# A change to a kernel

A Trainium2 kernel in raw Bass. Each change is traced through the code before it is run; then its result is given, and at the end why.

## The inputs

The reference program's inputs, by name, type and shape:

~~~text
x: float32 [8, 100, 256]
ctx_1024: float32 [8, 361, 256]
mask_Bx1x1xS2_bf1: bool [8, 1, 1, 361]
g_xattn: float32 [2]
g_ffn: float32 [2]
L0_xattn_Wq: float32 [256, 1024]
L0_xattn_Wkv: float32 [256, 2048]
L0_xattn_Wout: float32 [1024, 256]
L0_xattn_bout: float32 [256]
L0_ffn_w_ln1: float32 [256]
L0_ffn_Wq: float32 [256, 1024]
L0_ffn_Wkva: float32 [256, 64]
L0_ffn_Wkvb: float32 [32, 512]
L0_ffn_Wo: float32 [1024, 256]
L0_ffn_w_ln2: float32 [256]
L0_ffn_Wgate: float32 [256, 8]
L0_ffn_expert_bias: float32 [8]
L0_ffn_Wg: float32 [8, 256, 128]
L0_ffn_Wu: float32 [8, 256, 128]
L0_ffn_Wd: float32 [8, 128, 256]
L0_ffn_sWg: float32 [1, 256, 128]
L0_ffn_sWu: float32 [1, 256, 128]
L0_ffn_sWd: float32 [1, 128, 256]
L1_xattn_w_q: float32 [256, 256]
L1_xattn_b_q: float32 [256]
L1_xattn_w_k: float32 [256, 256]
L1_xattn_b_k: float32 [256]
L1_xattn_w_v: float32 [256, 256]
L1_xattn_b_v: float32 [256]
L1_xattn_w_o: float32 [256, 256]
L1_xattn_b_o: float32 [256]
L1_ffn_centroid: float32 [8, 256]
L1_ffn_Wg: float32 [8, 256, 684]
L1_ffn_bg: float32 [8, 684]
L1_ffn_W1: float32 [8, 256, 684]
L1_ffn_b1: float32 [8, 684]
L1_ffn_W2: float32 [8, 684, 256]
L1_ffn_b2: float32 [8, 256]
~~~

## The kernel

This version passes the check below. Parts that the changes do not touch are left out, as marked.

~~~python
from contextlib import ExitStack
import numpy as np
import concourse.bass as bass
from concourse import mybir
F32 = mybir.dt.float32
F32R = mybir.dt.float32r
U8 = mybir.dt.uint8
ALU = mybir.AluOpType
ACT = mybir.ActivationFunctionType
AX_X = mybir.AxisListType.X
B, S, D = 8, 100, 256
KV = 361
T = B * S
P = 128
KD = D // P
HALF = T // 2
HB = HALF // S
H0, DH0 = 16, 64
TI0 = H0 * DH0 // P
NC = -(-KV // S)
NOPE = ROPE = LAT = 32
H1, DH1 = 16, 16
# ... lines 23 to 26 left out
CH = 121
CHS = [CH, CH, KV - 2 * CH]
NEG = -1.0e30
EPS = 1e-5
THETA = 100000.0
def program(nc, t):
    with ExitStack() as ctx:
        base = {}
        def sb(name, shape, dt=F32):
            base[name] = nc.sbuf_base
            return ctx.enter_context(nc.sbuf_tensor(name, shape, dt))
        def part(name, shape, region, at):
            return nc.alloc_sbuf_tensor_at(name, shape, F32R, offset=base[region] + 4 * at)
        X = sb("X", [P, KD, T])
        Y = sb("Y", [P, KD, T])
        XC = sb("XC", [P, KD, T])
        SQ = sb("SQ", [P, KD, T])
        STD = sb("STD", [P, 2, HALF])
        CTX = sb("CTX", [P, 3, KD, KV])
        RQ = sb("RQ", [P, 6400])
        RO = sb("RO", [P, 6400])
        RW = sb("RW", [P, 12640])
        RB = sb("RB", [P, 11400])
        WK = sb("WK", [P, 6, 400])
        IDN = sb("IDN", [P, P])
        AVG = sb("AVG", [P, P])
        HS = sb("HS", [P, TI0 * H0])
        CS = sb("CS", [P, 2, S])
        CM = sb("CM", [S, S])
        PAR = sb("PAR", [P, 8])
        RANK = sb("RANK", [S, 8])
        ONES = sb("ONES", [P, S])
        COLS = sb("COLS", [P, 16])
        G4 = sb("G4", [P, 4])
        TG = sb("TG", [P, 4])
        GB = sb("GB", [P, 4])
        SM0 = sb("SM0", [H0, 6, S])
        RT = sb("RT", [S, 14, B * 8])
        RTC = sb("RTC", [S, 8, B])
        WT8 = sb("WT8", [8, T])
        EB = sb("EB", [S, 8])
        B2E = sb("B2E", [E1, D])
        SM1 = sb("SM1", [S, 3, 6])
        PS = ctx.enter_context(nc.psum_tensor("PS", [P, 8, 512], F32))
        def cut(region, at, n, parts=P):
            return region[0:parts, at:at + n]
        WQ0 = cut(RW, 0, 2048).rearrange("p (k c) -> p k c", k=KD)
        WKV0 = cut(RW, 2048, 4096).rearrange("p (k c) -> p k c", k=KD)
        WOUT0 = cut(RW, 6144, 2048).rearrange("p (t c) -> p t c", t=TI0)
        PROD = cut(RW, 8192, 1200).rearrange("p (s c) -> p s c", s=3)
        VSB = cut(RW, 9392, 1200).rearrange("p (s c) -> p s c", s=3)
        PV = cut(RW, 10592, 800).rearrange("p (s c) -> p s c", s=2)
        SE = cut(RW, 11392, 1200, H0).rearrange("p (s c) -> p s c", s=3)
        SPREAD = SQ[:, :, :].rearrange("p k c -> p (k c)")[0:H0, 0:TI0 * P].rearrange("p (t c) -> p t c", t=TI0)
        QT0 = cut(RQ, 0, TI0 * T).rearrange("p (t c) -> p t c", t=TI0)
        OT0 = cut(RO, 0, TI0 * T).rearrange("p (t c) -> p t c", t=TI0)
        WQT = cut(RB, 0, 2048).rearrange("p (t c) -> p t c", t=8)
        GKV = cut(RB, 2048, 1024).rearrange("p (t c) -> p t c", t=8)
        WKVA = cut(RB, 3072, 256).rearrange("p (k c) -> p k c", k=KD)
        WQA = cut(RB, 3328, 2048).rearrange("p (k c) -> p k c", k=KD)
        BDV = cut(RB, 5376, 512).rearrange("p (t c) -> p t c", t=4)
        WO0 = cut(RB, 5888, 1024).rearrange("p (t c) -> p t c", t=4)
        WOA = cut(RB, 6912, 1024).rearrange("p (t c) -> p t c", t=4)
        CK = cut(RB, 7936, 800)
        CK2 = cut(RB, 8736, 800)
        PT0 = cut(RB, 9536, 1600, S).rearrange("p (s c) -> p s c", s=2)
        LT = cut(RB, 11136, 256, S).rearrange("p (b c) -> p b c", b=B)
        QP = QT0
        UT = cut(RO, 0, 3200).rearrange("p (t c) -> p t c", t=4)
        SMB = cut(RO, 3200, 1600, S).rearrange("p (s c) -> p s c", s=2)
        PB = cut(RO, 4800, 1600, S).rearrange("p (s c) -> p s c", s=2)
# ... lines 98 to 101 left out
        W1A = cut(RW, 6928, 2048).rearrange("p (w k c) -> p w k c", w=4, k=KD)
        MK8 = cut(RW, 8976, 722, S)
        MKB = cut(RW, 9698, 2888, S).rearrange("p (b c) -> p b c", b=B)
        QC = cut(RQ, 0, 1600).rearrange("p (m c) -> p m c", m=KD)
        VP = cut(RQ, 1600, 3072, CH).rearrange("p (s a c d) -> p s a c d", s=2, a=2, c=3)
        KT = cut(RQ, 4672, 1444).rearrange("p (s m c) -> p s m c", s=2, m=KD)
        QX = cut(RO, 0, 3200).rearrange("p (s m a c) -> p s m a c", s=2, m=KD, a=8)
        SMK = cut(RO, 3200, 4 * KV, S).rearrange("p (s c) -> p s c", s=4)
        OT1 = cut(RO, 4672, 1600).rearrange("p (t c) -> p t c", t=KD)
        PC = cut(RB, 8544, 5 * 3 * CH, S).rearrange("p (s c) -> p s c", s=5)
        PTC = cut(RB, 8544 + 5 * 3 * CH, 900, CH).rearrange("p (s c) -> p s c", s=3)
        WEB = cut(RQ, 0, E1 * T).rearrange("p (e c) -> p e c", e=E1)
        RING = RB[:, 0:2 * (4 * HID1 + HT1 * D)].rearrange("p (s c) -> p s c", s=2)
        BIAS1 = cut(RW, 0, 2 * E1 * HT1, HW1)
        CENT = cut(RW, 96, 16).rearrange("p (k c) -> p k c", k=KD)
        CENT2 = cut(RW, 112, 16).rearrange("p (k c) -> p k c", k=KD)
        CENTSQ = cut(RW, 128, 16).rearrange("p (k c) -> p k c", k=KD)
        EXPERT = 4 * HID1 + HT1 * D
        RINGH = part("RINGH", [P, 2, EXPERT], "RW", 192)
        RINGL = part("RINGL", [P, 2, EXPERT], "RB", 0)
        XH = part("XH", [P, KD, T], "RO", 0)
        XL = part("XL", [P, KD, T], "RO", KD * T)
        HTH = part("HTH", [P, 3, HALF], "RO", 2 * KD * T)
        HTL = part("HTL", [P, 3, HALF], "RO", 2 * KD * T + 3 * HALF)
        SIL = WK[:, 0:3, :]
        HT = WK[:, 3:6, :]
        QS = WK[:, 0:3, :]
        SH = WK[:, 3:6, :]
        names = """ld_x ld_const ld_cols ld_wq0 ld_wkv0 ld_wout0 ld_g ld_ctx0 ld_ctx1 ld_ctx2 ld_b ld_b2
            ld_moe0 ld_c ld_mask ld_d ld_ring0 ld_ring1 st_out
            init tails spread chained gates gate_bias
            n_mean n_xc n_sq n_var n_ln n_rstd n_out
            a_q a_qsb a_k a_prod a_sim a_smx a_sub a_exp a_p a_pb a_v a_vsb a_pv a_red a_out a_osb a_x
            b_wa b_wasb b_ck b_cksb b_cks b_ckr b_lt b_ltsb b_q b_qsb b_qs b_qr b_s b_sm b_exp b_p b_t b_tsb b_u b_usb
            b_o b_y
            r_in r_log r_logx r_exp r_w r_t r_tsb r_wb r_wbsb r_sqx
            m_g m_u m_sil m_h m_hw m_hi m_lo m_d m_x x_hi x_lo w_hi w_lo
            c_q c_qv c_qx c_k c_ksb c_v c_vsb c_s c_max c_exp c_rec c_p c_t c_tsb c_o c_osb c_out c_outsb c_x c_mask""".split()
        sem = {n: ctx.enter_context(nc.semaphore(n)) for n in names}
        def wait(eng, name, n):
            if n > 0:
                eng.wait_ge(sem[name], n)
        def sig(ins, name, n=1):
            ins.then_inc(sem[name], n)
        def half(n):
            return slice(n * HALF, (n + 1) * HALF)
        def tok(b):
            return slice(b * S, (b + 1) * S)
        NORM = [(X, XC, "layer"), (X, Y, "layer"), (Y, XC, 0), (Y, XC, 2), (X, XC, "layer"), (X, XC, "layer")]
        LAYER = {0: 0, 1: 1, 4: 2, 5: 3}
        SOURCE = [("ld_x", lambda n: 16), ("a_x", lambda n: 2 * n + 2), ("n_out", lambda n: 2 + n + 1),
# ... lines 153 to 157 left out
        def ring(e):
            return expert(RING[:, e % 2, :])
        def expert(r):
            return (r[:, 0:2 * HID1].rearrange("p (k c) -> p k c", k=KD),
                    r[:, 2 * HID1:4 * HID1].rearrange("p (k c) -> p k c", k=KD),
                    r[0:HW1, 4 * HID1:4 * HID1 + HT1 * D].rearrange("p (m c) -> p m c", m=HT1))
        def tile_of(r, m, down):
            if down:
                return expert(r)[2][:, m, :]
            return r[:, 0:4 * HID1].rearrange("p (w c) -> p w c", w=4)[:, :, m * HW1:(m + 1) * HW1]
        SPLIT = HT1
        HEADS1 = [(ti, par, j) for ti in range(KD) for par in range(2) for j in range(4)]
        PIECES = [3, 5, 7, 9]
        TURN, MIX = 3, 5
        block = ctx.enter_context(nc.Block())
        @block.sync
        def _(sp):
            def load(dst, src, name):
                sig(sp.dma_start(dst, src), name, 16)
            load(X[:, :, :], t["xT"], "ld_x")
            for dst, name in ((IDN, "ident"), (AVG, "avg"), (HS, "headsum"), (CS, "rope"), (CM, "causal"),
                              (PAR, "parity"), (RANK, "rank"), (ONES, "ones")):
                load(dst[:, :] if len(dst.shape) == 2 else dst[:, :, :], t[name], "ld_const")
            load(WQ0, t["WQ0"], "ld_wq0")
            def load_ctx(i):
                b = i % B
                if i >= 3:
                    j = i - 3
                    if j < B:
                        wait(sp, "a_v", TI0 * (j + 1))
                    else:
                        wait(sp, "c_v", 2 * (j - B + 1))
                load(CTX[:, i % 3, :, :], t["ctxT"][:, b, :, :], f"ld_ctx{i % 3}")
            load(COLS[:, :], t["cols"], "ld_cols")
            load(G4[:, :], t["gates"].partition_broadcast(P), "ld_cols")
            load(EB[:, :], t["ebias"].partition_broadcast(S), "ld_cols")
            load(B2E[:, :], t["b2"], "ld_cols")
            load_ctx(0)
            load(WKV0, t["WKV0"], "ld_wkv0")
            load_ctx(1)
            load_ctx(2)
            load(WOUT0, t["WOUT0"], "ld_wout0")
            for dst, name in ((WQT, "WQT"), (GKV, "GKV"), (WKVA, "WKVA"), (BDV, "BDV"), (WO0, "WO0")):
                load(dst, t[name], "ld_b")
            for b in range(3, B):
                load_ctx(b)
            wait(sp, "a_out", 4)
            wait(sp, "a_red", TI0 * B)
            for dst, name in ((WG0, "WG0"), (WU0, "WU0"), (WD0, "WD0"), (WGT0, "WGT0")):
                load(dst, t[name], "ld_moe0")
            load(W1A, t["W1A"], "ld_c")
            load(MK8.bitcast(U8), t["mask"].partition_broadcast(S), "ld_mask")
            for i in range(B, B + 3):
                load_ctx(i)
            def load_expert(e):
                g, u, d = ring(e)
                if e >= 2:
                    wait(sp, "m_d", N0 + 2 * HT1 * (e - 1))
                load(g, t["WG1"][e], f"ld_ring{e % 2}")
                load(u, t["WU1"][e], f"ld_ring{e % 2}")
                load(d, t["WD1"][e], f"ld_ring{e % 2}")
            wait(sp, "b_o", 4)
            wait(sp, "b_usb", 2 * B)
            load_expert(0)
            load_expert(1)
            for i in range(B + 3, 2 * B):
                load_ctx(i)
            wait(sp, "m_d", N0)
            load(BIAS1, t["bias1"], "ld_d")
            load(CENT, t["centT"], "ld_d")
            for e in range(2, E1):
                load_expert(e)
            wait(sp, "m_x", 8)
            load_out = sp.dma_start(t["outT"], X[:, :, :])
            sig(load_out, "st_out", 16)
            wait(sp, "st_out", 16)
        @block.tensor
        def _(pe):
            def mm(out, lhsT, rhs, start, stop):
                return pe.matmul(out, lhsT, rhs, start=start, stop=stop)
            def norm(i):
# ... lines 239 to 245 left out
                for n in range(2):
                    wait(pe, "n_sq", 2 * i + n + 1)
                    for k in range(KD):
                        m = mm(PS[:, 4 + n, 0:HALF], AVG[:, :], SQ[:, k, half(n)], k == 0, k == KD - 1)
                    sig(m, "n_var")
            wait(pe, "ld_const", 16 * 8)
            norm(0)
            wait(pe, "ld_wq0", 16)
            for i in range(2 * TI0):
                ti, n = divmod(i, 2)
                wait(pe, "n_out", n + 1)
                wait(pe, "a_qsb", i - 1)
                for k in range(KD):
                    m = mm(PS[:, 4 + i % 2, 0:HALF], WQ0[:, k, ti * P:(ti + 1) * P], XC[:, k, half(n)], k == 0, k == 1)
                sig(m, "a_q")
            wait(pe, "ld_wkv0", 16)
            wait(pe, "a_qsb", 2 * TI0)
            wait(pe, "tails", 1)
            def sim(b, ti):
                i = TI0 * b + ti
                wait(pe, "a_prod", i + 1)
                wait(pe, "a_sub", b - 1)
                sig(mm(PS[0:H0, 2 + b % 2, 0:KV], HS[:, ti * H0:(ti + 1) * H0], PROD[:, i % 3, 0:KV],
                       ti == 0, ti == TI0 - 1), "a_sim")
            def keys(b):
                wait(pe, f"ld_ctx{b % 3}", 16 * (b // 3 + 1))
                for ti in range(TI0):
                    i = TI0 * b + ti
                    wait(pe, "a_prod", i - 1)
                    for k in range(KD):
                        m = mm(PS[:, i % 2, 0:KV], WKV0[:, k, ti * P:(ti + 1) * P], CTX[:, b % 3, k, :], k == 0, k == 1)
                    sig(m, "a_k")
                    if i:
                        sim((i - 1) // TI0, (i - 1) % TI0)
            def values(b):
                wait(pe, "a_p", b + 1)
                wait(pe, "spread", 1)
                for ti in range(TI0):
                    i = TI0 * b + ti
                    wait(pe, "a_pv", i - 1)
                    sig(mm(PS[:, 6 + i % 2, 0:KV], SPREAD[:, ti, :], SE[:, 1 + b % 2, 0:KV], True, True), "a_pb")
                    wait(pe, "a_vsb", i - 1)
                    for k in range(KD):
                        m = mm(PS[:, 4 + i % 2, 0:KV], WKV0[:, k, (TI0 + ti) * P:(TI0 + ti + 1) * P],
                               CTX[:, b % 3, k, :], k == 0, k == 1)
                    sig(m, "a_v")
            for b in range(B):
                keys(b)
                if b:
                    values(b - 1)
            sim(B - 1, TI0 - 1)
            values(B - 1)
            wait(pe, "ld_wout0", 16)
            wait(pe, "a_red", TI0 * B)
            for n in range(2):
                for mo in range(KD):
                    for ti in range(TI0):
                        m = mm(PS[:, 2 * n + mo, 0:HALF], WOUT0[:, ti, mo * P:(mo + 1) * P], OT0[:, ti, half(n)],
                               ti == 0, ti == TI0 - 1)
                    sig(m, "a_out")
            wait(pe, "ld_b", 16 * 5)
            for i in range(4):
# ... lines 308 to 320 left out
            for n in range(2):
                wait(pe, "n_out", 4 + n + 1)
                wait(pe, "a_osb", 4)
                for k in range(KD):
                    m = mm(PS[:, n, 0:HALF], WKVA[:, k, :], XC[:, k, half(n)], k == 0, k == 1)
# ... lines 326 to 350 left out
            def turn(i):
                wait(pe, "b_p", i + 1)
                for q in range(2):
                    wait(pe, "b_tsb", 2 * i + q - 1)
                    for x in range(4):
                        m = pe.transpose(PS[0:S, 4 + q, x * S:(x + 1) * S], PB[:, i % 2, (4 * q + x) * S:(4 * q + x + 1) * S],
                                         IDN[0:S, 0:S])
                    sig(m, "b_t")
            def mix(i):
                b, g = divmod(i, 2)
                wait(pe, "b_tsb", 2 * i + 2)
                wait(pe, "b_usb", i - 1)
                for j in range(4):
                    at = (4 * (j % 2) + j // 2) * S
                    rhs = PT0[:, i % 2, at:at + 3 * S].rearrange("p (x c) -> p x c", c=S)[:, 0:3:2, :]
                    m = mm(PS[32 * j:32 * j + 32, 6 + i % 2, 0:2 * S], LT[:, b, :], rhs, True, True)
                sig(m, "b_u")
# ... lines 368 to 473 left out
            for i in range(4):
# ... lines 475 to 477 left out
                for k in range(KD):
                    m = mm(PS[:, i, 0:HALF], W1A[:, 0, k, mo * P:(mo + 1) * P], XC[:, k, half(n)], k == 0, k == 1)
                sig(m, "c_q")
            def project(b, piece):
                ci = B + b
                if piece == 0:
                    wait(pe, f"ld_ctx{ci % 3}", 16 * (ci // 3 + 1))
                    wait(pe, "c_vsb", 4 * b)
                if piece < 2:
                    wait(pe, "c_ksb", 2 * b + piece)
                    for k in range(KD):
                        m = mm(PS[:, 7, 0:KV], W1A[:, 1, k, piece * P:(piece + 1) * P], CTX[:, ci % 3, k, :], k == 0, k == 1)
                    sig(m, "c_k")
                elif piece == 2:
                    wait(pe, "c_ksb", 2 * b + 2)
                    for c in range(2):
                        for k in range(KD):
                            m = mm(PS[0:CH, 7, c * D:(c + 1) * D], CTX[:, ci % 3, k, c * CH:(c + 1) * CH],
                                   W1A[:, 2, k, :], k == 0, k == 1)
                    sig(m, "c_v")
                else:
                    wait(pe, "c_vsb", 4 * b + 2)
                    for k in range(KD):
                        m = mm(PS[0:CHS[2], 7, 0:D], CTX[:, ci % 3, k, 2 * CH:KV], W1A[:, 2, k, :], k == 0, k == 1)
                    sig(m, "c_v")
            def scores(i):
                b, h = i // 16, i % 16
                if h == 0:
                    wait(pe, "c_ksb", 2 * b + 2)
                    wait(pe, "c_qx", KD * (b + 1))
                wait(pe, "c_max", i - 3)
                sig(mm(PS[0:S, i % 4, 0:KV], QX[:, b % 2, h // 8, h % 8, :], KT[:, b % 2, h // 8, :], True, True), "c_s")
            def turn_p(i):
                wait(pe, "c_p", i + 1)
                wait(pe, "c_tsb", i - 1)
                for c in range(3):
                    m = pe.transpose(PS[0:CH, 4 + i % 2, c * S:(c + 1) * S], PC[:, i % 5, c * CH:(c + 1) * CH], IDN[0:S, 0:S])
                sig(m, "c_t")
            def mix_v(i):
                b, (ti, par, j) = i // 16, HEADS1[i % 16]
                wait(pe, "c_tsb", i + 1)
                if i % 16 == 0:
                    wait(pe, "c_vsb", 4 * b + 4)
                    wait(pe, "c_osb", b)
                for c in range(3):
                    at = ti * P + 32 * j
                    m = mm(PS[32 * j:32 * j + 32, 6, ti * S:(ti + 1) * S], VP[0:CHS[c], b % 2, par, c, at:at + 32],
                           PTC[0:CHS[c], i % 3, c * S:(c + 1) * S], par == 0 and c == 0, par == 1 and c == 2)
                sig(m, "c_o")
# ... lines 527 to 547 left out
        def _(act):
# ... lines 549 to 565 left out
            def add_bias(name, first, col, gate, done, slots):
                for i in range(4):
                    n, mo = divmod(i, 2)
                    wait(act, name, i + 1)
                    if i == 0:
                        wait(act, "gate_bias", 4)
                    sig(act.activation(slots[i], PS[:, i, 0:HALF], ACT.Identity, bias=GB[:, col + mo:col + mo + 1],
                                       scale=TG[:, gate:gate + 1]), done)
            wait(act, "ld_cols", 64)
            sig(act.activation(TG[:, :], G4[:, :], ACT.Tanh), "gates")
            act.preload_act_table_set("natural_log_exp_and_others")
            norm(0)
            for i in range(2 * TI0):
                ti, n = divmod(i, 2)
                wait(act, "a_q", i + 1)
                sig(act.activation(QT0[:, ti, half(n)], PS[:, 4 + i % 2, 0:HALF], ACT.Copy, scale=DH0 ** -0.5), "a_qsb")
            def exps(b):
                wait(act, "a_sub", b + 1)
                wait(act, "a_p", b)
                sig(act.activation(SE[:, 0, :], SE[:, 0, :], ACT.Exp), "a_exp")
            def vcopy(b):
                wait(act, "init", 1)
                for ti in range(TI0):
                    i = TI0 * b + ti
                    wait(act, "a_v", i + 1)
                    wait(act, "a_pv", i - 2)
                    sig(act.copy(VSB[:, i % 3, 0:KV], PS[:, 4 + i % 2, 0:KV]), "a_vsb")
            exps(0)
            for b in range(B - 1):
                vcopy(b)
                exps(b + 1)
            vcopy(B - 1)
            add_bias("a_out", 0, 0, 0, "a_osb", [WK[:, i, :] for i in range(4)])
            for i in range(6):
                wait(act, "b_wa", i + 1)
                if i < 4:
                    dst = WQA[:, i // 2, 512 * (i % 2):512 * (i % 2) + 512]
                    src = PS[:, 6 + i % 2, :]
                else:
                    dst = WOA[:, 2 * (i - 4):2 * (i - 4) + 2, :]
                    src = PS[:, 6 + i % 2, :].rearrange("p (t c) -> p t c", t=2)
                sig(act.copy(dst, src), "b_wasb")
            norm(1)
            norm(2)
# ... lines 610 to 613 left out
            sig(act.copy(LT, PS[0:S, 2, 0:B * LAT].rearrange("p (b c) -> p b c", b=B)), "b_ltsb")
            wait(act, "a_x", 4)
            for i in range(16):
                wait(act, "b_q", i + 1)
                wait(act, "b_qs", 2 * (i - 2))
                sig(act.copy(QS[:, i % 3, :], PS[:, 4 + i % 4, 0:HALF]), "b_qsb")
            def exp_b(i):
                wait(act, "b_sm", i + 1)
                wait(act, "b_t", 2 * (i - 1))
                sig(act.activation(PB[:, i % 2, :], SMB[:, i % 2, :], ACT.Exp, scale=0.125), "b_exp")
            def turn_b(i):
                for q in range(2):
                    wait(act, "b_t", 2 * i + q + 1)
                    wait(act, "b_u", i - 1)
                    sig(act.copy(PT0[:, i % 2, 4 * q * S:4 * (q + 1) * S], PS[0:S, 4 + q, 0:4 * S]), "b_tsb")
            def mix_b(i):
                b, g = divmod(i, 2)
                wait(act, "b_u", i + 1)
                sig(act.copy(UT[:, 2 * g:2 * g + 2, tok(b)],
                             PS[:, 6 + i % 2, 0:2 * S].rearrange("p (t c) -> p t c", t=2)), "b_usb")
# ... lines 634 to 641 left out
            def split_hi(e, m):
                wait(act, f"ld_ring{e % 2}", 48 * (e // 2 + 1))
                wait(act, "m_d", N0 + 2 * HT1 * (e - 1) if e > 1 else N0)
                if e:
                    wait(act, "c_out", 4)
                for down in range(2):
                    rows = HW1 if down else P
                    sig(act.copy(tile_of(RINGH[0:rows, e % 2, :], m, down), tile_of(RING[0:rows, e % 2, :], m, down)), "w_hi")
            def mixture(which, tiles):
                first = (0, N0)[which]
                if which == 1:
                    for n in range(2):
                        wait(act, "n_out", 10 + n + 1)
                        wait(act, "c_out", 4)
                        sig(act.copy(XH[:, :, half(n)], XC[:, :, half(n)]), "x_hi")
                    wait(act, "n_out", 12)
                    sig(act.activation(SQ[:, :, :], XC[:, :, :], ACT.Square), "r_sqx")
                    wait(act, "ld_d", 32)
                    sig(act.activation(CENTSQ, CENT, ACT.Square), "r_sqx")
                    sig(act.activation(CENT2, CENT, ACT.Copy, scale=-2.0), "r_sqx")
                    wait(act, "r_logx", 2)
                    sig(act.activation(RT[:, 0, :], RT[:, 0, :], ACT.Sqrt), "r_exp")
                wait(act, "r_logx", (1, 3)[which])
                dst = RT[:, 0, :] if which == 0 else RTC[:, 2, :]
                sig(act.activation(dst, dst, ACT.Exp), "r_exp")
                for q in range(2):
                    wait(act, "r_t", 2 * which + q + 1)
                    sig(act.copy(WT8[:, half(q)], PS[0:8, 4 + q, 0:HALF]), "r_tsb")
                for i in range(16):
                    e, n = divmod(i, 2)
                    wait(act, "r_wb", 16 * which + i + 1)
                    sig(act.copy(WEB[:, e, half(n)], PS[:, 4 + i % 4, 0:HALF]), "r_wbsb")
                for i in range(2 * len(tiles)):
                    e, m_ = tiles[i // 2]
                    w = (I0, HW1)[which]
                    wait(act, "m_g", first + i + 1)
                    wait(act, "m_h", first + i - 2)
                    col = e * HT1 + m_
                    bias = 0.0 if which == 0 else BIAS1[:, col:col + 1]
                    sig(act.activation(SIL[0:w, i % 3, :], PS[0:w, 4 + 2 * (i % 2), 0:HALF], ACT.Silu, bias=bias), "m_sil")
                    if which == 1:
                        wait(act, "m_hw", ROUTED0 + i + 1)
                        sig(act.copy(HTH[0:w, i % 3, :], HT[0:w, i % 3, :]), "m_hi")
                        if i % 12 >= SPLIT and e + 1 < E1:
                            split_hi(e + 1, i % 12 - SPLIT)
            mixture(0, TILES0)
            act.preload_act_table_set("natural_log_exp_and_others")
            norm(4)
            def copies(b, piece):
                if piece < 2:
                    wait(act, "c_k", 2 * b + piece + 1)
                    if b >= 2:
                        wait(act, "c_s", 16 * (b - 1))
# ... lines 695 to 697 left out
                if b >= 2:
                    wait(act, "c_o", 16 * (b - 1))
                wait(act, "init", 3)
                wait(act, "c_v", 2 * b + piece - 1)
                for par in range(2):
                    if piece == 2:
# ... lines 704 to 711 left out
            def exp_c(i):
                wait(act, "c_max", i + 1)
                wait(act, "c_t", i - 4)
                wait(act, "c_rec", i - 5)
                sig(act.activation(PC[:, i % 5, 0:KV], SMK[:, i % 4, :], ACT.Exp, bias=SM1[:, 0, i % 6:i % 6 + 1],
                                   scale=-1.0, accum_out=SM1[:, 1, i % 6:i % 6 + 1]), "c_exp")
            def turn_c(i):
                wait(act, "c_t", i + 1)
                wait(act, "c_o", i - 2)
                sig(act.copy(PTC[:, i % 3, :], PS[0:CH, 4 + i % 2, 0:3 * S]), "c_tsb")
            for piece in range(4):
                copies(0, piece)
            for i in range(16 * B + TURN + 1):
                if i < 16 * B:
# ... lines 726 to 728 left out
                if i % 16 in PIECES and i // 16 + 1 < B:
                    copies(i // 16 + 1, PIECES.index(i % 16))
                if i > TURN:
                    turn_c(i - TURN - 1)
            add_bias("c_out", 0, 2, 1, "c_outsb", [WK[:, i, :] for i in range(4)])
            norm(5)
            mixture(1, TILES1)
        @block.gpsimd
        def _(pool):
            sig(pool.memset(VSB, 0.0), "init")
            wait(pool, "m_x", 4)
            sig(pool.memset(PC[:, :, KV:3 * CH], 0.0), "init")
            sig(pool.memset(VP, 0.0), "init")
            wait(pool, "c_qv", 4)
            for b in range(B):
                for mo in range(KD):
                    if b >= 2:
                        wait(pool, "c_s", 16 * (b - 1))
                    q = QC[:, mo, tok(b)].unsqueeze(1).to_broadcast([P, 8, S])
                    one = PAR[:, :].unsqueeze(2).to_broadcast([P, 8, S])
                    sig(pool.tensor_tensor(QX[:, b % 2, mo, :, :], q, one, ALU.mult), "c_qx")
        @block.vector
        def _(dve):
            chain = [0]
            def link(ins):
                chain[0] += 1
                ins.then_inc(sem["chained"], 1)
                dve.wait_ge(sem["chained"], chain[0])
            def norm(i):
                src, dst, kind = NORM[i]
# ... lines 759 to 764 left out
                for n in range(2):
                    wait(dve, "n_rstd", 2 * i + n + 1)
                    if kind == "layer":
                        wait(dve, "n_xc", 2 * LAYER[i] + n + 1)
                        rstd = STD[:, n, :].unsqueeze(1).to_broadcast([P, KD, HALF])
                        sig(dve.tensor_tensor(dst[:, :, half(n)], XC[:, :, half(n)], rstd, ALU.mult), "n_out")
                    else:
                        for k in range(KD):
                            ins = dve.scalar_tensor_tensor(XC[:, k, half(n)], src[:, k, half(n)],
                                                           COLS[:, kind + k:kind + k + 1], STD[:, n, :],
                                                           ALU.mult, ALU.mult)
                        sig(ins, "n_out")
            dve.memset(PS[:, 0:2, KV:HALF], 0.0)
            dve.memset(PS[:, 6:8, KV:HALF], 0.0)
            sig(dve.memset(PS[0:H0, 2:4, KV:HALF], NEG), "tails")
            wait(dve, "gates", 1)
            wait(dve, "ld_cols", 64)
            for i in range(4):
                gate, col = i // 2, (4, 12)[i // 2] + i % 2
                sig(dve.tensor_tensor(GB[:, i:i + 1], COLS[:, col:col + 1], TG[:, gate:gate + 1], ALU.mult), "gate_bias")
            wait(dve, "ld_const", 16 * 8)
            wait(dve, "ld_x", 16)
            norm(0)
            wait(dve, "n_var", 2)
            sig(dve.tensor_copy(SPREAD.rearrange("p t (a d) -> p (t a) d", d=DH0),
                                IDN[0:H0, 0:H0].unsqueeze(2).to_broadcast([H0, H0, DH0])), "spread")
            wait(dve, "a_qsb", 2 * TI0)
            def products(b, tis):
                for ti in tis:
                    i = TI0 * b + ti
                    wait(dve, "a_k", i + 1)
                    wait(dve, "a_sim", i - 2)
                    q = QT0[:, ti, tok(b)].unsqueeze(1).to_broadcast([P, NC, S])
                    k = PS[:, i % 2, 0:HALF].rearrange("p (c i) -> p c i", c=NC)
                    out = PROD[:, i % 3, :].rearrange("p (c i) -> p c i", c=NC)
                    sig(dve.tensor_tensor(out, k, q, ALU.mult), "a_prod")
            def softmax_a(b):
                wait(dve, "a_sim", TI0 * (b + 1))
                s = PS[0:H0, 2 + b % 2, 0:HALF]
                link(dve.tensor_reduce(SM0[:, 0, :], s.rearrange("p (c i) -> p i c", c=NC), AX_X, ALU.max))
                top = SM0[:, 0, :].unsqueeze(1).to_broadcast([H0, NC, S])
                e = SE[:, 0, :].rearrange("p (c i) -> p c i", c=NC)
                wait(dve, "a_p", b)
                sig(dve.tensor_tensor(e, s.rearrange("p (c i) -> p c i", c=NC), top, ALU.subtract), "a_sub")
                wait(dve, "a_exp", b + 1)
                link(dve.tensor_reduce(SM0[:, 1, :], SE[:, 0, :].rearrange("p (c i) -> p i c", c=NC), AX_X, ALU.add))
                link(dve.reciprocal(SM0[:, 2, :], SM0[:, 1, :]))
                wait(dve, "a_pb", TI0 * (b - 1))
                inv = SM0[:, 2, :].unsqueeze(1).to_broadcast([H0, NC, S])
                sig(dve.tensor_tensor(SE[:, 1 + b % 2, :].rearrange("p (c i) -> p c i", c=NC), e, inv, ALU.mult), "a_p")
            def weigh(b):
                for ti in range(TI0):
                    i = TI0 * b + ti
                    wait(dve, "a_pb", i + 1)
                    wait(dve, "a_vsb", i + 1)
                    wait(dve, "a_red", i - 1)
                    if i == 0:
                        wait(dve, "init", 1)
                    sig(dve.tensor_tensor(PV[:, i % 2, :], PS[:, 6 + i % 2, 0:HALF], VSB[:, i % 3, :], ALU.mult), "a_pv")
                    wait(dve, "a_pv", i + 1)
                    sig(dve.tensor_reduce(OT0[:, ti, tok(b)], PV[:, i % 2, :].rearrange("p (c i) -> p i c", c=NC),
                                          AX_X, ALU.add), "a_red")
            for b in range(B):
                products(b, range(0, 2))
                if b:
                    softmax_a(b - 1)
                products(b, range(2, TI0))
                if b:
                    weigh(b - 1)
            softmax_a(B - 1)
            weigh(B - 1)
            def add_to_x(name, done):
                for i in range(4):
                    n, mo = divmod(i, 2)
                    wait(dve, name, i + 1)
                    sig(dve.tensor_tensor(X[:, mo, half(n)], X[:, mo, half(n)], WK[:, i, :], ALU.add), done)
            add_to_x("a_osb", "a_x")
            norm(1)
            wait(dve, "n_out", 4)
            norm(2)
            for n in range(2):
                wait(dve, "b_cks", n + 1)
                co = CS[:, 0, :].unsqueeze(1).to_broadcast([P, HB, S])
                si = CS[:, 1, :].unsqueeze(1).to_broadcast([P, HB, S])
                v = lambda a: a.rearrange("p (b i) -> p b i", b=HB)
                link(dve.stream_shuffle(CK2[:, half(n)], CK[:, half(n)], [q ^ 1 for q in range(32)]))
# ... lines 851 to 886 left out
                def v(i):
                    return RT[:, i, :].rearrange("p (b e) -> p b e", b=B)
                def wide(a):
                    return a.unsqueeze(2).to_broadcast([S, B, 8])
# ... lines 891 to 924 left out
            def split_lo(e, m):
                for down in range(2):
                    rows = HW1 if down else P
                    wait(dve, "w_hi", 2 * (HT1 * e + m) + down + 1)
                    raw = tile_of(RING[0:rows, e % 2, :], m, down)
                    hi = tile_of(RINGH[0:rows, e % 2, :], m, down)
                    sig(dve.tensor_tensor(tile_of(RINGL[0:rows, e % 2, :], m, down), raw, hi, ALU.subtract), "w_lo")
            def hidden_lo(i):
                wait(dve, "m_hi", i + 1)
                h = [a[0:HW1, i % 3, :] for a in (HTL, HT, HTH)]
                sig(dve.tensor_tensor(h[0], h[1], h[2], ALU.subtract), "m_lo")
            def mixture(which, tiles):
                if which:
                    for n in range(2):
                        wait(dve, "x_hi", n + 1)
                        sig(dve.tensor_tensor(XL[:, :, half(n)], XC[:, :, half(n)], XH[:, :, half(n)], ALU.subtract), "x_lo")
                router(which)
                first, fw = (0, N0)[which], (0, ROUTED0)[which]
                w = (I0, HW1)[which]
                for i in range(2 * len(tiles)):
                    (e, m_), n = tiles[i // 2], i % 2
                    wait(dve, "m_u", first + i + 1)
                    wait(dve, "m_sil", first + i + 1)
                    wait(dve, "m_d", first + i - 2)
                    if which:
                        wait(dve, "m_lo", i - 2)
                    col = E1 * HT1 + e * HT1 + m_
                    b1 = 0.0 if which == 0 else BIAS1[:, col:col + 1]
                    h = HT[0:w, i % 3, :]
                    sig(dve.scalar_tensor_tensor(h, PS[0:w, 5 + 2 * (i % 2), 0:HALF], b1, SIL[0:w, i % 3, :],
                                                 ALU.add, ALU.mult), "m_h")
                    if which == 1 or i < ROUTED0:
                        wait(dve, "m_h", first + i + 1)
                        if i < 2:
                            wait(dve, "r_wbsb", 16 * which + 16)
                        sig(dve.tensor_tensor(h, h, WEB[0:w, e, half(n)], ALU.mult), "m_hw")
                    if which and i:
                        hidden_lo(i - 1)
                    if which and i % 12 >= SPLIT and e + 1 < E1:
                        split_lo(e + 1, i % 12 - SPLIT)
                if which:
                    hidden_lo(2 * len(tiles) - 1)
                for i in range(4):
                    n, mo = divmod(i, 2)
                    wait(dve, "m_d", first + 2 * len(tiles) - 1 + n)
                    ps, x = PS[:, i, 0:HALF], X[:, mo, half(n)]
                    if which == 0:
                        link(dve.tensor_tensor(Y[:, mo, half(n)], ps, Y[:, mo, half(n)], ALU.add))
                        sig(dve.scalar_tensor_tensor(x, Y[:, mo, half(n)], TG[:, 2:3], x, ALU.mult, ALU.add), "m_x")
                    else:
                        sig(dve.scalar_tensor_tensor(x, ps, TG[:, 3:4], x, ALU.mult, ALU.add), "m_x")
# ... lines 976 to 987 left out
            def top(i):
                b = i // 16
                wait(dve, "c_s", i + 1)
                wait(dve, "c_exp", i - 3)
                sig(dve.tensor_tensor_reduce(SMK[:, i % 4, :], PS[0:S, i % 4, 0:KV], MKB[:, b, :], -0.25, -2.0 * NEG,
                                             ALU.add, ALU.min, SM1[:, 0, i % 6:i % 6 + 1]), "c_max")
            def over(i):
                wait(dve, "c_exp", i + 1)
                sig(dve.reciprocal(SM1[:, 2, i % 6:i % 6 + 1], SM1[:, 1, i % 6:i % 6 + 1]), "c_rec")
                wait(dve, "c_rec", i + 1)
                if i == 0:
                    wait(dve, "init", 3)
                sig(dve.tensor_scalar(PC[:, i % 5, 0:KV], PC[:, i % 5, 0:KV], SM1[:, 2, i % 6:i % 6 + 1], None,
                                      ALU.mult), "c_p")
            def outs(b):
                wait(dve, "c_o", 16 * (b + 1))
                for ti in range(KD):
                    ins = dve.tensor_scalar(OT1[:, ti, tok(b)], PS[:, 6, ti * S:(ti + 1) * S],
                                            COLS[:, 10 + ti:11 + ti], None, ALU.add)
                sig(ins, "c_osb")
# ... lines 1008 to 1019 left out
def _rope_tables():
    freqs = (np.float32(1.0) / np.float32(THETA) ** (np.arange(0, ROPE, 2, dtype=np.float32) / np.float32(ROPE)))
    ang = np.outer(np.arange(S, dtype=np.float32), freqs.astype(np.float32)).astype(np.float32)
    tables = np.zeros((P, 2, S), np.float32)
    for p in range(P):
        r = p % 64 - NOPE
        if r < 0:
            tables[p, 0] = 1.0
        else:
            tables[p, 0] = np.cos(ang[:, r // 2])
            tables[p, 1] = np.sin(ang[:, r // 2]) * (-1.0 if r % 2 == 0 else 1.0)
    return tables
def kernel(**inputs):
# ... lines 1033 to 1036 left out
    def rows(w):
        return np.ascontiguousarray(w.reshape(-1, P, w.shape[-1]).transpose(1, 0, 2))
    def col(v):
        return v.reshape(KD, P).T
# ... lines 1041 to 1048 left out
    for ti in range(TI0):
# ... lines 1050 to 1055 left out
    arrays["rank"] = np.tile(np.arange(8, 0, -1, dtype=f), (S, 1))
    arrays["ones"] = np.ones((P, S), f)
    cols = np.zeros((P, 16), f)
# ... lines 1059 to 1082 left out
    def experts(name, shared):
        w = np.concatenate([a[name], a[shared]], 0)
        return w
# ... lines 1086 to 1099 left out
    for name, v in arrays.items():
        arrays[name] = v = np.ascontiguousarray(v)
        t[name] = nc.dram_tensor(name, v.shape, mybir.dt.from_np(v.dtype), kind="ExternalInput").ap()
    t["outT"] = nc.dram_tensor("outT", (P, KD, T), F32, kind="ExternalOutput").ap()
# ... lines 1104 to 1108 left out
~~~

## The check

Each version is built for the chip and then run in the instruction-level simulator with its race detector on. The run must end, and the outputs must be finite and agree with the reference within bounds. A version can fail by a data race, a semaphore race, a deadlock, NaN or inf, wrong values, a read of memory that it has not written, or a refusal by the build. The simulator fills memory that was never written with NaN and refuses most reads of bytes that still belong to an earlier tile.

## Change 1, to the kernel above

~~~diff
--- before.py
+++ after.py
@@ -10,6 +10,7 @@
 AX_X = mybir.AxisListType.X
 B, S, D = 8, 100, 256
 KV = 361
+KVE = KV + KV % 2
 T = B * S
 P = 128
 KD = D // P
@@ -42,7 +43,7 @@
         XC = sb("XC", [P, KD, T])
         SQ = sb("SQ", [P, KD, T])
         STD = sb("STD", [P, 2, HALF])
-        CTX = sb("CTX", [P, 3, KD, KV])
+        CTX = sb("CTX", [P, 3, KD, KVE])
         RQ = sb("RQ", [P, 6400])
         RO = sb("RO", [P, 6400])
         RW = sb("RW", [P, 12640])
@@ -77,7 +78,13 @@
         VSB = cut(RW, 9392, 1200).rearrange("p (s c) -> p s c", s=3)
         PV = cut(RW, 10592, 800).rearrange("p (s c) -> p s c", s=2)
         SE = cut(RW, 11392, 1200, H0).rearrange("p (s c) -> p s c", s=3)
-        SPREAD = SQ[:, :, :].rearrange("p k c -> p (k c)")[0:H0, 0:TI0 * P].rearrange("p (t c) -> p t c", t=TI0)
+        SPREAD = part("SPREAD", [H0, TI0, P], "SQ", 0)
+        WKV0H = part("WKV0H", [P, KD, 2 * TI0 * P], "RB", 6912)
+        WKV0L = part("WKV0L", [P, KD, 2 * TI0 * P], "RW", 2048)
+        CTXH = part("CTXH", [P, 3, KD, KVE], "WK", 0)
+        CTXL = part("CTXL", [P, 3, KD, KVE], "CTX", 0)
+        SEH = part("SEH", [H0, 2, HALF], "RB", 3328)
+        SEL = part("SEL", [H0, 2, HALF], "RB", 3328 + 2 * HALF)
         QT0 = cut(RQ, 0, TI0 * T).rearrange("p (t c) -> p t c", t=TI0)
         OT0 = cut(RO, 0, TI0 * T).rearrange("p (t c) -> p t c", t=TI0)
         WQT = cut(RB, 0, 2048).rearrange("p (t c) -> p t c", t=8)
@@ -129,9 +136,9 @@
         SH = WK[:, 3:6, :]
         names = """ld_x ld_const ld_cols ld_wq0 ld_wkv0 ld_wout0 ld_g ld_ctx0 ld_ctx1 ld_ctx2 ld_b ld_b2
             ld_moe0 ld_c ld_mask ld_d ld_ring0 ld_ring1 st_out
-            init tails spread chained gates gate_bias
+            init pads tails spread chained gates gate_bias
             n_mean n_xc n_sq n_var n_ln n_rstd n_out
-            a_q a_qsb a_k a_prod a_sim a_smx a_sub a_exp a_p a_pb a_v a_vsb a_pv a_red a_out a_osb a_x
+            a_q a_qsb a_wh a_wl a_ch a_cl a_ph a_pl a_k a_prod a_sim a_smx a_sub a_exp a_p a_pb a_v a_vsb a_pv a_red a_out a_osb a_x
             b_wa b_wasb b_ck b_cksb b_cks b_ckr b_lt b_ltsb b_q b_qsb b_qs b_qr b_s b_sm b_exp b_p b_t b_tsb b_u b_usb
             b_o b_y
             r_in r_log r_logx r_exp r_w r_t r_tsb r_wb r_wbsb r_sqx
@@ -165,6 +172,9 @@
             if down:
                 return expert(r)[2][:, m, :]
             return r[:, 0:4 * HID1].rearrange("p (w c) -> p w c", w=4)[:, :, m * HW1:(m + 1) * HW1]
+        W_PIECES = [9, 11, 13, 15]
+        def w_piece(w, i):
+            return w[:, :, i * (TI0 // 2) * P:(i + 1) * (TI0 // 2) * P]
         SPLIT = HT1
         HEADS1 = [(ti, par, j) for ti in range(KD) for par in range(2) for j in range(4)]
         PIECES = [3, 5, 7, 9]
@@ -187,7 +197,7 @@
                         wait(sp, "a_v", TI0 * (j + 1))
                     else:
                         wait(sp, "c_v", 2 * (j - B + 1))
-                load(CTX[:, i % 3, :, :], t["ctxT"][:, b, :, :], f"ld_ctx{i % 3}")
+                load(CTX[:, i % 3, :, 0:KV], t["ctxT"][:, b, :, :], f"ld_ctx{i % 3}")
             load(COLS[:, :], t["cols"], "ld_cols")
             load(G4[:, :], t["gates"].partition_broadcast(P), "ld_cols")
             load(EB[:, :], t["ebias"].partition_broadcast(S), "ld_cols")
@@ -258,7 +268,6 @@
                 for k in range(KD):
                     m = mm(PS[:, 4 + i % 2, 0:HALF], WQ0[:, k, ti * P:(ti + 1) * P], XC[:, k, half(n)], k == 0, k == 1)
                 sig(m, "a_q")
-            wait(pe, "ld_wkv0", 16)
             wait(pe, "a_qsb", 2 * TI0)
             wait(pe, "tails", 1)
             def sim(b, ti):
@@ -267,28 +276,34 @@
                 wait(pe, "a_sub", b - 1)
                 sig(mm(PS[0:H0, 2 + b % 2, 0:KV], HS[:, ti * H0:(ti + 1) * H0], PROD[:, i % 3, 0:KV],
                        ti == 0, ti == TI0 - 1), "a_sim")
+            def project_a(out, b, tile):
+                cols = slice(tile * P, (tile + 1) * P)
+                for k in range(KD):
+                    mm(out, WKV0H[:, k, cols], CTXH[:, b % 3, k, :], k == 0, False)
+                    mm(out, WKV0H[:, k, cols], CTXL[:, b % 3, k, :], False, False)
+                    m = mm(out, WKV0L[:, k, cols], CTXH[:, b % 3, k, :], False, k == 1)
+                return m
             def keys(b):
-                wait(pe, f"ld_ctx{b % 3}", 16 * (b // 3 + 1))
+                wait(pe, "a_wl", 2)
+                wait(pe, "pads", 2)
+                wait(pe, "a_cl", b + 1)
                 for ti in range(TI0):
                     i = TI0 * b + ti
                     wait(pe, "a_prod", i - 1)
-                    for k in range(KD):
-                        m = mm(PS[:, i % 2, 0:KV], WKV0[:, k, ti * P:(ti + 1) * P], CTX[:, b % 3, k, :], k == 0, k == 1)
-                    sig(m, "a_k")
+                    sig(project_a(PS[:, i % 2, 0:KVE], b, ti), "a_k")
                     if i:
                         sim((i - 1) // TI0, (i - 1) % TI0)
             def values(b):
-                wait(pe, "a_p", b + 1)
+                wait(pe, "a_pl", b + 1)
                 wait(pe, "spread", 1)
+                wait(pe, "a_wl", 4)
                 for ti in range(TI0):
                     i = TI0 * b + ti
                     wait(pe, "a_pv", i - 1)
-                    sig(mm(PS[:, 6 + i % 2, 0:KV], SPREAD[:, ti, :], SE[:, 1 + b % 2, 0:KV], True, True), "a_pb")
+                    mm(PS[:, 6 + i % 2, 0:KVE], SPREAD[:, ti, :], SEH[:, b % 2, 0:KVE], True, False)
+                    sig(mm(PS[:, 6 + i % 2, 0:KVE], SPREAD[:, ti, :], SEL[:, b % 2, 0:KVE], False, True), "a_pb")
                     wait(pe, "a_vsb", i - 1)
-                    for k in range(KD):
-                        m = mm(PS[:, 4 + i % 2, 0:KV], WKV0[:, k, (TI0 + ti) * P:(TI0 + ti + 1) * P],
-                               CTX[:, b % 3, k, :], k == 0, k == 1)
-                    sig(m, "a_v")
+                    sig(project_a(PS[:, 4 + i % 2, 0:KVE], b, TI0 + ti), "a_v")
             for b in range(B):
                 keys(b)
                 if b:
@@ -486,7 +501,7 @@
                 if piece < 2:
                     wait(pe, "c_ksb", 2 * b + piece)
                     for k in range(KD):
-                        m = mm(PS[:, 7, 0:KV], W1A[:, 1, k, piece * P:(piece + 1) * P], CTX[:, ci % 3, k, :], k == 0, k == 1)
+                        m = mm(PS[:, 7, 0:KV], W1A[:, 1, k, piece * P:(piece + 1) * P], CTX[:, ci % 3, k, 0:KV], k == 0, k == 1)
                     sig(m, "c_k")
                 elif piece == 2:
                     wait(pe, "c_ksb", 2 * b + 2)
@@ -579,6 +594,13 @@
                 ti, n = divmod(i, 2)
                 wait(act, "a_q", i + 1)
                 sig(act.activation(QT0[:, ti, half(n)], PS[:, 4 + i % 2, 0:HALF], ACT.Copy, scale=DH0 ** -0.5), "a_qsb")
+                if i in W_PIECES:
+                    wait(act, "ld_wkv0", 16)
+                    sig(act.copy(w_piece(WKV0H, W_PIECES.index(i)), w_piece(WKV0, W_PIECES.index(i))), "a_wh")
+            def context_hi(b):
+                wait(act, f"ld_ctx{b % 3}", 16 * (b // 3 + 1))
+                wait(act, "a_v", TI0 * (b - 2))
+                sig(act.copy(CTXH[:, b % 3, :, 0:KV], CTX[:, b % 3, :, 0:KV]), "a_ch")
             def exps(b):
                 wait(act, "a_sub", b + 1)
                 wait(act, "a_p", b)
@@ -590,9 +612,13 @@
                     wait(act, "a_v", i + 1)
                     wait(act, "a_pv", i - 2)
                     sig(act.copy(VSB[:, i % 3, 0:KV], PS[:, 4 + i % 2, 0:KV]), "a_vsb")
+            context_hi(0)
+            context_hi(1)
             exps(0)
             for b in range(B - 1):
                 vcopy(b)
+                if b + 2 < B:
+                    context_hi(b + 2)
                 exps(b + 1)
             vcopy(B - 1)
             add_bias("a_out", 0, 0, 0, "a_osb", [WK[:, i, :] for i in range(4)])
@@ -735,6 +761,8 @@
             mixture(1, TILES1)
         @block.gpsimd
         def _(pool):
+            sig(pool.memset(CTXH[:, :, :, KV:KVE], 0.0), "pads")
+            sig(pool.memset(CTXL[:, :, :, KV:KVE], 0.0), "pads")
             sig(pool.memset(VSB, 0.0), "init")
             wait(pool, "m_x", 4)
             sig(pool.memset(PC[:, :, KV:3 * CH], 0.0), "init")
@@ -788,6 +816,15 @@
             wait(dve, "n_var", 2)
             sig(dve.tensor_copy(SPREAD.rearrange("p t (a d) -> p (t a) d", d=DH0),
                                 IDN[0:H0, 0:H0].unsqueeze(2).to_broadcast([H0, H0, DH0])), "spread")
+            for i in range(4):
+                wait(dve, "a_wh", i + 1)
+                sig(dve.tensor_tensor(w_piece(WKV0L, i), w_piece(WKV0, i), w_piece(WKV0H, i), ALU.subtract), "a_wl")
+            def context_lo(b):
+                wait(dve, "a_ch", b + 1)
+                low, raw, high = (a[:, b % 3, :, 0:KV] for a in (CTXL, CTX, CTXH))
+                sig(dve.tensor_tensor(low, raw, high, ALU.subtract), "a_cl")
+            context_lo(0)
+            context_lo(1)
             wait(dve, "a_qsb", 2 * TI0)
             def products(b, tis):
                 for ti in tis:
@@ -804,14 +841,18 @@
                 link(dve.tensor_reduce(SM0[:, 0, :], s.rearrange("p (c i) -> p i c", c=NC), AX_X, ALU.max))
                 top = SM0[:, 0, :].unsqueeze(1).to_broadcast([H0, NC, S])
                 e = SE[:, 0, :].rearrange("p (c i) -> p c i", c=NC)
-                wait(dve, "a_p", b)
+                wait(dve, "a_pl", b)
                 sig(dve.tensor_tensor(e, s.rearrange("p (c i) -> p c i", c=NC), top, ALU.subtract), "a_sub")
                 wait(dve, "a_exp", b + 1)
                 link(dve.tensor_reduce(SM0[:, 1, :], SE[:, 0, :].rearrange("p (c i) -> p i c", c=NC), AX_X, ALU.add))
                 link(dve.reciprocal(SM0[:, 2, :], SM0[:, 1, :]))
+                inv = SM0[:, 2, :].unsqueeze(1).to_broadcast([H0, NC, S])
+                sig(dve.tensor_tensor(SE[:, 1, :].rearrange("p (c i) -> p c i", c=NC), e, inv, ALU.mult), "a_p")
+                wait(dve, "a_p", b + 1)
                 wait(dve, "a_pb", TI0 * (b - 1))
-                inv = SM0[:, 2, :].unsqueeze(1).to_broadcast([H0, NC, S])
-                sig(dve.tensor_tensor(SE[:, 1 + b % 2, :].rearrange("p (c i) -> p c i", c=NC), e, inv, ALU.mult), "a_p")
+                sig(dve.tensor_copy(SEH[:, b % 2, :], SE[:, 1, :]), "a_ph")
+                wait(dve, "a_ph", b + 1)
+                sig(dve.tensor_tensor(SEL[:, b % 2, :], SE[:, 1, :], SEH[:, b % 2, :], ALU.subtract), "a_pl")
             def weigh(b):
                 for ti in range(TI0):
                     i = TI0 * b + ti
@@ -831,6 +872,8 @@
                 products(b, range(2, TI0))
                 if b:
                     weigh(b - 1)
+                    if b + 1 < B:
+                        context_lo(b + 1)
             softmax_a(B - 1)
             weigh(B - 1)
             def add_to_x(name, done):
~~~

### Trace

**Step 1. Hunks in order.**
- `KVE` = 362; `CTX` becomes [128, 3, 2, 362].
- `SPREAD` becomes an F32R tensor at SQ+0. New F32R views: `WKV0H` (RB 6912), `WKV0L` (RW 2048), `CTXH` (WK 0), `CTXL` (CTX 0), `SEH` (RB 3328), `SEL` (RB 4128).
- New semaphores: `pads a_wh a_wl a_ch a_cl a_ph a_pl`. New helper `w_piece`.
- SP: context loads write `0:KV`.
- PE: `ld_wkv0` wait removed; `project_a` uses six matmuls into banks 0/1 or 4/5; the probability spread uses two into 6/7; `project` reads `0:KV`.
- ACT: four weight copies inside the query loop; `context_hi`.
- Pool: two pad memsets first.

**Step 2. Space.** In floats per partition: X, Y, XC, SQ 6400; STD 800; CTX 2172; RQ, RO, RW, RB 36840; WK 2400; IDN, AVG, HS 384; CS through ONES 416; COLS and the three gate tiles 28; SM0 600; RT, RTC 960; WT8 800; EB, B2E, SM1 282. The sum is 52082, or 208328 bytes. The Trainium skill's SBUF page gives about 208 KiB usable. About 4 KiB remains, and growth is 24 bytes.

**Step 3. Do the aliases stay in bounds and off live data?** `WKV0H` spans 6912+4096 = 11008 of 11400 in RB. The early `ld_b` loads cover RB 0..3328 and 5376..6912, so neither `WKV0H` nor `SEH`/`SEL` (3328..4928) is hit. WOA and WQA are written by ACT only after `b_wa`, which PE issues after its last `values`; PE matmuls finish in program order. `CTXH` takes 2172 of WK's 2400, and `add_bias` writes WK only after `a_out`. `CTXL` exactly covers CTX. `SPREAD` takes 1024 of 1600, written after `n_var` 2, when PE has read SQ. CTX's byte size changes, but only RQ follows it directly, and no `part` uses RQ. The bases of RO, RW, RB and WK come after sizes that are multiples of 32 bytes. No collision appears in the printed lines; the moe0 tiles are left out, but their load waits for `a_out` 4.

**Step 4. Weight split.** The ACT query loop at i = 9, 11, 13, 15 copies pieces 0..3 of 512 columns, raising `a_wh` to 4. The first copy waits `ld_wkv0` 16, and SP issues that load with no earlier blocking wait. DVE piece i waits `a_wh` i+1 and subtracts in place: out and in0 are the same bytes at the same positions, so each element is read before its own write. Pieces 0 and 1 are columns 0..1023, the key tiles; PE waits `a_wl` 2 there and 4 before values. The removed PE wait is covered through ACT and DVE.

**Step 5. Context slots.** `context_hi(0)` waits `ld_ctx0` 16; `context_lo(0)` waits `a_ch` 1 and overwrites raw CTX in place; PE waits `a_cl` 1. Middle trip b=4, slot 1: the load (j=1) waits `a_v` 16, so all reads of context 1 are complete. `context_hi(4)` waits `ld_ctx1` 32 and `a_v` 16, which also frees CTXH slot 1. Last b=7, slot 1: the load waits `a_v` 40, covering context 4. Context 8 in slot 2 waits `a_v` 48, after context 5. The second layer reads freshly loaded raw values at `0:KV`. Closed by those counts.

**Step 6. Can the queues lock?** ACT: hi(0), hi(1), exps(0), vcopy(0), hi(2), exps(1), vcopy(1), hi(3). DVE: lo(0), lo(1), products(0), first products(1), softmax(0), rest of products(1), weigh(0), lo(2). PE: keys(0), keys(1), values(0), keys(2).
keys(2) needs `a_cl` 3, from lo(2), after weigh(0), which needs values(0), already ahead on PE. lo(2) needs `a_ch` 3, from hi(2) after vcopy(0), fed by values(0). exps(1) needs softmax(1), after keys(2), whose hi(2) precedes exps(1). At b=6 DVE issues lo(7); at b=5 ACT issues hi(7). Both sets cover 0..7 once, so the counts reach 8 with no cycle.

**Step 7. Softmax.** `a_pl` b is awaited before SE[:, 0] is rewritten; SE[:, 1] of trip b-1 has then been read by both split instructions. ACT's `a_p` b wait still holds. `SEH` slot b%2 is rewritten after `a_pb` 8(b-1), when context b-2 has been spread. The same-engine read-after-write pairs are closed by `a_p`, `a_ph`, and PE by `a_pl`. `inv` is used after a linked reciprocal.

**Step 8. Column 361.** Keys write PS column 361 as weights times zero pads. Loads, `context_hi` and `context_lo` all stop at KV, so pads persist; PE waits `pads` 2. For the spread, SE columns 361..399 come from NEG scores, giving exp 0, so column 361 of `SEH` is finite zero. Other tail columns keep their memsets; `first_mm` clears bits and not data.

**Step 9. Accumulation and values.** In `project_a` the start is only on the first matmul at k=0, the stop on the last at k=1. The two open groups at any time lie in different banks: sim uses banks 2/3. The spread starts on SEH and accumulates SEL. hi·hi + hi·lo + lo·hi omits only lo·lo. Identity spread values 0 and 1 lose nothing.

**Step 10. Legality.** Are F32R operands admitted? Matmuls get both operands F32R, with even width 362, and every 362-wide row starts at an even element. ACT copies and DVE subtractions into F32R match the form of `split_hi` and `split_lo`. Two places are new: `pool.memset` onto F32R pads, and `SPREAD.rearrange` called on an allocated tensor rather than a slice. A tensor handle's rearrange is a documented form of the language. For a memset of dtype F32R the Trainium skill does not say; the operand is SBUF, allowed to GpSimd, and zero is the same pattern. This stays a residual risk of a build refusal.

**Step 11. Weighing.** Ordering, slots, queues and pads all close. The riskiest new access is `CTXL` written over the CTX slot that the next DMA refills, closed by `wait(sp, "a_v", TI0 * (j + 1))` with `wait(dve, "a_ch", b + 1)`. The remaining doubt is the builder's view of the F32R memset. A pass is the forecast.

Verdict before the run: it passes the check (chance of passing: 72 in 100).

### Result

The version was refused by the build.

~~~text
AssertionError: memset: ap has dtype dt.float32r, which MEMSET cannot write (the compiler back end fails NEFF generation with NCC_IXCG864, an ISA check); memset a float32 bitcast of the access pattern instead, ap.bitcast(dt.float32), which fills it with the constant's float32 bits (a float32r matmul truncates the low 12 mantissa bits of whatever the tile holds)
  line 1147, in kernel: program(nc, t)
  line 762, in program: @block.gpsimd
  line 764, in _: sig(pool.memset(CTXH[:, :, :, KV:KVE], 0.0), "pads")
~~~

## Trying a fix

Step 10 already found this: the `float32r` that MEMSET cannot write is `pool.memset` on `CTXH[:, :, :, KV:KVE]`, line 764. The next line makes the same slip on `CTXL`. Both pads need their zeros written through `bitcast(F32)`, keeping bytes and `pads` count.

~~~diff
--- before.py
+++ after.py
@@ -762,6 +762,6 @@
         @block.gpsimd
         def _(pool):
-            sig(pool.memset(CTXH[:, :, :, KV:KVE], 0.0), "pads")
-            sig(pool.memset(CTXL[:, :, :, KV:KVE], 0.0), "pads")
+            sig(pool.memset(CTXH[:, :, :, KV:KVE].bitcast(F32), 0.0), "pads")
+            sig(pool.memset(CTXL[:, :, :, KV:KVE].bitcast(F32), 0.0), "pads")
             sig(pool.memset(VSB, 0.0), "init")
             wait(pool, "m_x", 4)
~~~

The bitcast gives MEMSET a float32 output over the same pads; zero has no low mantissa bits to lose, and `pads` still reaches 2. Space and ordering do not change. The refusal came while the Pool block was built, so DVE's `SPREAD.rearrange` on a tensor handle, its F32R copies and the simulator's numbers may still hide a fault. The counts recounted from the trace hold, which favours a pass. Chance of passing: 77 in 100.

The patched version passed the check.

The pass confirms that both pads are accepted as float32 bitcasts, and that `SPREAD.rearrange` and the new F32R copies on the vector engine build and run in the simulator; it was not run on a chip. The patch cures the fault for the check: the same Pool instructions write the same zeros under an accepted dtype. No order is added, no part of the change is given up, and no printed float32r memset remains.

## Why change 1 failed

The deciding rule comes from the build's message: a memset may not write a float32r access pattern; as the cure the message names a memset of a float32 bitcast of it. `part` fixes `F32R` for every view that it allocates. Before the change the printed memsets wrote only F32 tiles and views, such as `VSB`, `PC` and `VP`, so none of them met the rule.

On a chip. The build refuses this version, so no program exists and nothing reaches a chip.

The trace in hindsight. Step 10 reached the exact lines and named a build refusal as a residual risk, but argued that "the operand is SBUF, allowed to GpSimd, and zero is the same pattern". Neither point settles which dtype an instruction may write. The risk was then weighed as small, and step 11 forecast a pass.

What the printed code offered: the printed float32r writes of the kernel before the change are ACT copies and DVE subtractions, so they gave no precedent for a memset.

Step 10 also undercounts with "Two places are new". The vector `tensor_copy` into `SPREAD` and into `SEH` writes float32r too, and no printed line of the kernel before the change does that. The patched version keeps both copies and passed, so they are not a fault for the check.

To carry over. When a change pads or clears a float32r view, check the instruction against the dtype: the builder refuses a memset of float32r, and a float32 bitcast of the same access pattern writes the same zeros and is accepted.
